# A change to a kernel

A Trainium2 kernel in raw Bass. Each change is traced through the code before it is run; then its result is given, and at the end why.

## The inputs

From the reference program:

~~~python
kernel_name = 'mk_perceiver_d2_seqx_r8_b15bf7'
~~~

The reference program's inputs, by name, type and shape:

~~~text
x: float32 [1, 64, 128]
ctx_1024: float32 [1, 6272, 128]
L0_xattn_Wq: float32 [128, 128]
L0_xattn_bq: float32 [128]
L0_xattn_Wk: float32 [128, 128]
L0_xattn_bk: float32 [128]
L0_xattn_Wv: float32 [128, 128]
L0_xattn_bv: float32 [128]
L0_xattn_Wo: float32 [128, 128]
L0_xattn_bo: float32 [128]
L0_attn_Wq: float32 [16, 64, 128]
L0_attn_bq: float32 [16, 64]
L0_attn_Wk: float32 [16, 64, 128]
L0_attn_bk: float32 [16, 64]
L0_attn_Wv: float32 [16, 64, 128]
L0_attn_bv: float32 [16, 64]
L0_attn_proj: float32 [1024, 128]
L0_ffn_router_w: float32 [128, 8]
L0_ffn_w1: float32 [8, 128, 128]
L0_ffn_w2: float32 [8, 128, 128]
L0_ffn_shared_gate_up: float32 [128, 256]
L0_ffn_shared_down: float32 [128, 128]
L0_ffn_shared_gate_w: float32 [128, 1]
L1_xattn_Wq: float32 [128, 128]
L1_xattn_bq: float32 [128]
L1_xattn_Wk: float32 [128, 128]
L1_xattn_bk: float32 [128]
L1_xattn_Wv: float32 [128, 128]
L1_xattn_bv: float32 [128]
L1_xattn_Wp: float32 [128, 128]
L1_xattn_bp: float32 [128]
L1_xattn_q_gamma: float32 [8]
L1_xattn_q_beta: float32 [8]
L1_xattn_k_gamma: float32 [8]
L1_xattn_k_beta: float32 [8]
L1_attn_qkv_w: float32 [384, 128]
L1_attn_qkv_b: float32 [384]
L1_attn_proj_w: float32 [128, 128]
L1_attn_proj_b: float32 [128]
L1_ffn_gate_w: float32 [128, 32]
L1_ffn_shared_gate_w: float32 [128, 256]
L1_ffn_shared_up_w: float32 [128, 256]
L1_ffn_shared_down_w: float32 [256, 128]
L1_ffn_routed_gate_w: float32 [32, 128, 256]
L1_ffn_routed_up_w: float32 [32, 128, 256]
L1_ffn_routed_down_w: float32 [32, 256, 128]
~~~

## The kernel

This version passes the check below. Parts that the changes do not touch are left out, as marked.

~~~python
from contextlib import ExitStack
import numpy as np
import concourse.bass as bass
from concourse import mybir
F32 = mybir.dt.float32
F32R = mybir.dt.float32r
U32 = mybir.dt.uint32
ALU = mybir.AluOpType
ACT = mybir.ActivationFunctionType
AX = mybir.AxisListType.X
P = 128
T = 64
D = 128
S = 6272
H = 16
DH = D // H
# ... lines 17 to 21 left out
BT = 4
NB = -(-NT // BT)
CW = BT * P
AUG = DH + 1
SH = 16
SD = 64
NP_ = SH // 2
E0, E1 = 8, 32
F0, F1 = 128, 256
EW = 3 * F1
# ... lines 32 to 36 left out
CTX_PIECES = [0, 512, 1536, 3072, 4608, S]
MAXN = 2 * NB
# ... lines 39 to 44 stand in the diff
    l, g = divmod(G, NG)
    return l * (NB + (NG - 1) * MAXN) + (NB + (g - 1) * MAXN if g else 0)
def width(c):
    return min(CW, S - c * CW)
def tiles(i):
# ... lines 50 to 55 stand in the diff
        ("w1", P, (E0 + 2) * F0), ("w2", P, E0 * D), ("sdown0", P, D), ("router0", P, E0 + 1)]
CONST = [("ident", P, P), ("avg", P, P), ("sel", P, 2 * AUG), ("fold", P, T), ("hmask", QROWS, HG),
         ("headmask", P, H), ("causal", P, T), ("iota", P, E1), ("cos", T, DH), ("sin", T, DH),
         ("qgb", QROWS, 2), ("kgb", P, 2), ("x", T, D)]
ROWS = [("bv0", T, D), ("bo0", T, D), ("bv1", T, D), ("bp1", T, D), ("bproj1", T, D), ("bqkv1", T, 3 * D)]
SMALL1 = [("wv1", P, D), ("wp1", P, D), ("wproj1", P, D), ("gate1", P, E1)]
RAW1 = [("wk1", P, D), ("wq1", P, D), ("cen", P, P), ("cen3", P, NG * QROWS), ("bk1", P, 1), ("bq1x3", QROWS, NG)]
TAIL1 = [("wqkv1", P, 3 * D), ("sgu1", P, 2 * F1), ("sdown1", P, 2 * D)]
# ... lines 64 to 67 left out
assert (E1 - NEAR) * EW <= words("early") + words("late")
def perceiver(nc, ctxT, packs, experts, out):
    with ExitStack() as ctx:
        def sb(name, shape, dt=F32):
            return ctx.enter_context(nc.sbuf_tensor(name, shape, dt))
        def sem(name):
            return ctx.enter_context(nc.semaphore(name))
        ps = ctx.enter_context(nc.psum_tensor("ps", [P, 8, 512], F32))
        arena = sb("arena", [P, 3 * S])
        ctx_sb, khi, klo = arena[:, 0:S], arena[:, S:2 * S], arena[:, 2 * S:3 * S]
        kst = sb("kst", [P, 2, S], F32R)
        qst = sb("qst", [P, NG, GQ], F32R)
        vaug = sb("vaug", [P, NT, H, AUG])
        prob = sb("prob", [P, 2, BT * GQ])
        w0 = sb("w0", [P, words("early") + words("late")])
        consts = sb("consts", [P, words("const")])
        rows = sb("rows", [T, words("rows")])
        small1 = sb("small1", [P, words("small1")])
# ... lines 86 to 91 stand in the diff
        yT2 = sb("yT2", [P, 2 * T])
        attT = sb("attT", [P, T])
        avsb = sb("avsb", [P, GQ])
        eps_col = sb("eps_col", [P, 1])
        mx = sb("mx", [P, 2, NB])
        mneg = sb("mneg", [P, 2])
        mhl = sb("mhl", [P, 2, 2])
        st6 = sb("st6", [T, 6])
        mv = sb("mv", [T, 2])
        lnv = sb("lnv", [T, 1])
        rstd = sb("rstd", [T, 1])
        stat = sb("stat", [P, 4 * 16])
        idx8 = sb("idx8", [P, 8], U32)
        view = {}
# ... lines 106 to 113 left out
        ident = view["ident"]
        yT = yT2[:, 0:T]
        x = view["x"]
        flat = prob.rearrange("p a b -> p (a b)")
        q_a, q_b = scratch[:, 0:256], scratch[:, 256:512]
        sa_q, sa_k, sa_s = flat[:, 0:1024], flat[:, 1024:1536], flat[:, 1536:2048]
        sa_pT, sa_v = flat[:, 0:1024], scratch[:, 0:1024]
        s1_qkv, s1_r = scratch[0:T, 0:3 * D], scratch[0:T, 3 * D:7 * D]
        SL = (E0 + 2) // 2
        f0_sig, f0_h, f0_hT = (flat[:, k * SL * F0:(k + 1) * SL * F0] for k in range(3))
# ... lines 124 to 132 stand in the diff
        in_ctx = [sem(f"in_ctx{i}") for i in range(len(CTX_PIECES) - 1)]
        in_stack = [[sem(f"in_stack{s}{k}") for k in range(len(KC))] for s in range(2)]
        in_exp = [sem(f"in_exp{i}") for i in range(3)]
        zeroed = sem("zeroed")
        v_ones = sem("v_ones")
        ones_set = sem("ones_set")
        k_proj = sem("k_proj")
        k_full = sem("k_full")
        k_split = sem("k_split")
        k_sq = sem("k_sq")
# ... lines 143 to 149 stand in the diff
        max_made = sem("max_made")
        max_read = sem("max_read")
        shift_cols = sem("shift_cols")
        shift_rows = sem("shift_rows")
        shift_ready = sem("shift_ready")
        scores_done = sem("scores_done")
        exp_done = sem("exp_done")
        av_done = sem("av_done")
        acc_copied = sem("acc_copied")
        o_ready = sem("o_ready")
# ... lines 160 to 166 stand in the diff
            return once[name]
        block = ctx.enter_context(nc.Block())
        @block.sync
        def _(sp):
# ... lines 171 to 174 left out
            def stack(l, g, k):
                G = NG * l + g
                b0, b1 = KC[k]
                a, b = b0 * CW, min(b1 * CW, S)
                sp.wait_ge(k_split, l * NB + min(b1, NB))
                if G >= 2:
                    sp.wait_ge(scores_done, NB * (G - 2) + b1)
                for r, src in ((0, khi), (1, khi), (2, klo)):
# ... lines 183 to 210 left out
            load_experts(1, NEAR, E1)
# ... lines 212 to 222 left out
            sp.wait_ge(ev("out_ready"), 1)
            sp.dma_start(out, x).then_inc(out_stored, 16)
            sp.wait_ge(out_stored, 16)
        @block.gpsimd
        def _(pool):
            nc.gpsimd.memset(vaug[:, :, :, DH], 1.0).then_inc(v_ones, 1)
            pool.wait_ge(v_ones, 1)
# ... lines 230 to 248 stand in the diff
            def link(ins):
                n[0] += 1
                ins.then_inc(act_step, 1)
                act.wait_ge(act_step, n[0])
            nc.scalar.preload_act_table_set("natural_log_exp_and_others")
# ... lines 254 to 259 left out
            def keys0(c):
                a, b = c * CW, c * CW + width(c)
                act.wait_ge(k_proj, c + 1)
# ... lines 263 to 274 stand in the diff
                        v = (c - 1) % 2
                        a, b = (c - 1) * CW, (c - 1) * CW + width(c - 1)
                        act.wait_ge(k_var, c)
                        link(nc.scalar.activation(khi[:, a:b], ps[:, 2 + v, 0:b - a], ACT.Ln, bias=eps_col[:, 0:1]))
                        nc.scalar.activation(khi[:, a:b], khi[:, a:b], ACT.Exp, scale=-0.5).then_inc(k_rstd, 1)
                    key_step[0] = c + 1
            def exps(l):
                for g in range(NG):
                    for i in range(NB):
# ... lines 284 to 288 left out
                        b0 = 2 * (B % 2)
                        nc.scalar.activation(prob[:, B % 2, 0:w],
# ... lines 291 to 299 stand in the diff
            for c in range(-KEYS_AHEAD, NB):
                if c + KEYS_AHEAD < NB:
# ... lines 302 to 304 left out
            exps(0)
            act.wait_ge(ev("l1_weights"), 1)
# ... lines 307 to 322 stand in the diff
            nc.scalar.activation(stat[:, 10:11], ps[:, 6, E0:E0 + 1], ACT.Tanh, scale=0.5).then_inc(ev("ffn0_exp"), 1)
            act.wait_ge(ev("ffn0_hidden"), 1)
# ... lines 325 to 333 stand in the diff
            for c in range(NB):
                v_out(1, c)
            exps(1)
            norm_std("ln4")
# ... lines 338 to 347 stand in the diff
            def link(ins):
                n[0] += 1
                ins.then_inc(dve_step, 1)
                dve.wait_ge(dve_step, n[0])
# ... lines 352 to 364 stand in the diff
                qv = q_b[0:QROWS, :].rearrange("p (g q) -> p g q", g=NG)
                for h in range(HG):
                    last = V.tensor_scalar(qst[0:QROWS, :, h * T:(h + 1) * T], qv, view["hmask"][:, h:h + 1], None, ALU.mult)
                last.then_inc(q_ready, 1)
            def max_chunk(G, m):
                k, p = m // 2, m % 2
                dve.wait_ge(max_made, max_count(G) + m + 1)
                V.reduce_max(mx[:, p, k:k + 1], ps[:, 4 + m % 2, 0:width(k)], AX).then_inc(max_read, 1)
            def max_pair(G, k):
                dve.wait_ge(max_made, max_count(G) + k + 1)
                b0 = 4 + 2 * (k % 2)
                V.tensor_reduce(mx[:, :, k], ps[:, b0:b0 + 2, 0:width(k)], AX, ALU.max).then_inc(max_read, 1)
            def shift(G):
                dve.wait_ge(max_read, max_count(G + 1))
                link(V.tensor_reduce(mneg[:, :], mx[:, :, :], AX, ALU.max))
                link(V.tensor_scalar(mneg[:, :], mneg[:, :], -1.0, None, ALU.mult))
                link(V.tensor_copy(mhl[:, :, 0].bitcast(F32R), mneg[:, :]))
                V.tensor_tensor(mhl[:, :, 1].bitcast(F32R), mneg[:, :], mhl[:, :, 0], ALU.subtract).then_inc(shift_cols, 1)
# ... lines 383 to 385 left out
            def copy_acc(G):
                dve.wait_ge(av_done, NB * (G + 1))
                if G >= 1:
# ... lines 389 to 402 stand in the diff
                dve.wait_ge(k_full, c + 1)
                V.scalar_tensor_tensor(klo[:, a:b], ps[:, c % 2, 0:width(c)], view["bk0"], khi[:, a:b],
                                       ALU.add, ALU.subtract).then_inc(k_split, 1)
            def cross(l):
                G0 = NG * l
                for k in range(NB):
                    if l == 0 and k + KEYS_AHEAD < NB:
                        split(k + KEYS_AHEAD)
# ... lines 411 to 415 left out
                for g in range(NG):
                    for i in range(NB):
# ... lines 418 to 427 left out
                        if G == 0 and i == 1:
# ... lines 429 to 434 stand in the diff
                            V.tensor_copy(wq1c[:, :], ps[:, 7, 0:NG * QROWS]).then_inc(ev("l1_weights"), 1)
                copy_acc(G0 + NG - 1)
            def cross_out(l, bv, bo, tag):
                dve.wait_ge(o_ready, NG * (l + 1))
                o = ps[0:T, 7, 0:H * AUG].rearrange("p (h a) -> p h a", a=AUG)
                link(V.reciprocal(stat[0:T, 0:H], o[:, :, DH]))
                att = y[:, :].rearrange("p (h a) -> p h a", a=DH)
                link(V.tensor_tensor(att, o[:, :, 0:DH], stat[0:T, 0:H].unsqueeze(2).to_broadcast([T, H, DH]), ALU.mult))
                V.tensor_tensor(y[:, :], y[:, :], bv, ALU.add).then_inc(ev(f"{tag}_att"), 1)
                link(V.tensor_tensor(x, x, bo, ALU.add))
                dve.wait_ge(ev(f"{tag}_attps"), 1)
                V.tensor_copy(attT[:, :], ps[:, 6, 0:T]).then_inc(ev(f"{tag}_attT"), 1)
                dve.wait_ge(ev(f"{tag}_proj"), 1)
                link(V.tensor_tensor(x, ps[0:T, 6, 128:256], x, ALU.add))
            def softmax(tag, bnk):
                s3 = sa_s[:].rearrange("p (j k) -> p j k", k=T)
                mask = view["causal"].unsqueeze(1).to_broadcast([P, 8, T])
                dve.wait_ge(ev(f"{tag}_scores"), 1)
                link(V.tensor_tensor(s3, ps[:, bnk, :].rearrange("p (j k) -> p j k", k=T), mask, ALU.add))
                link(V.tensor_reduce(stat[:, 0:8], s3, AX, ALU.max))
                V.tensor_tensor(s3, s3, stat[:, 0:8].unsqueeze(2).to_broadcast([P, 8, T]),
                                ALU.subtract).then_inc(ev(f"{tag}_shifted"), 1)
                dve.wait_ge(ev(f"{tag}_exp"), 1)
                link(V.tensor_reduce(stat[:, 8:16], s3, AX, ALU.add))
                link(V.reciprocal(stat[:, 8:16], stat[:, 8:16]))
                V.tensor_tensor(s3, s3, stat[:, 8:16].unsqueeze(2).to_broadcast([P, 8, T]),
                                ALU.mult).then_inc(ev(f"{tag}_probs"), 1)
# ... lines 462 to 469 left out
            split(0)
            split(1)
            dve.wait_ge(ev("q0_ps"), 1)
            link(V.tensor_tensor(q_a[0:QROWS, :].rearrange("p (g q) -> p g q", g=NG),
                                 ps[0:QROWS, 6, 256:256 + NG * T].rearrange("p (g q) -> p g q", g=NG),
                                 view["bq0x3"].unsqueeze(2).to_broadcast([QROWS, NG, T]), ALU.add))
            stack_queries()
            for c in range(2, KEYS_AHEAD):
                split(c)
# ... lines 479 to 481 left out
            norm("ln1")
# ... lines 483 to 485 left out
            for hh in range(2):
                r = slice(64 * hh, 64 * hh + 64)
                V.tensor_tensor(q3[r, :, r], ps[r, 4, :].rearrange("p (j q) -> p j q", q=T),
# ... lines 489 to 497 stand in the diff
            dve.wait_ge(ev("sa0_proj"), 1)
            link(V.scalar_tensor_tensor(x, ps[0:T, 7, 0:D], SD ** -0.5, x, ALU.mult, ALU.add))
            norm("ln2", 2)
            dve.wait_ge(ev("ffn0_logits"), 1)
            lg = stat[:, 16:16 + E0]
            link(V.tensor_copy(lg, ps[:, 6, 0:E0]))
            link(V.max(stat[:, 24:32], lg))
            V.tensor_scalar(stat[:, 8:9], stat[:, 24:25], -1.0, None, ALU.mult).then_inc(ev("ffn0_negmax"), 1)
            link(V.max_index(idx8[:, :], stat[:, 24:32], lg))
            link(V.tensor_copy(stat[:, 32:34], idx8[:, 0:2]))
            link(V.tensor_scalar(stat[:, 40:48], view["iota"][:, 0:E0], stat[:, 32:33], None, ALU.is_equal))
            link(V.scalar_tensor_tensor(stat[:, 40:48], view["iota"][:, 0:E0], stat[:, 33:34], stat[:, 40:48],
                                        ALU.is_equal, ALU.add))
            dve.wait_ge(ev("ffn0_exp"), 1)
            link(V.reciprocal(stat[:, 9:10], stat[:, 9:10]))
            wt = stat[:, 56:56 + SL]
            V.scalar_tensor_tensor(wt[0:T, :], stat[0:T, 0:SL], stat[0:T, 9:10], stat[0:T, 40:40 + SL],
                                   ALU.mult, ALU.mult)
            V.scalar_tensor_tensor(wt[T:P, 0:E0 - SL], stat[T:P, SL:E0], stat[T:P, 9:10], stat[T:P, 40 + SL:48],
                                   ALU.mult, ALU.mult)
            V.tensor_scalar(wt[T:P, SL - 2:SL - 1], stat[T:P, 10:11], 0.5, 0.5, ALU.mult, ALU.add)
            dve.wait_ge(ev("ffn0_sig"), 1)
            link(V.tensor_scalar(f0_sig[:], f0_sig[:], 0.5, 0.5, ALU.mult, ALU.add))
            hid = ps[:, 4:6, :].rearrange("p a b -> p (a b)")
            link(V.tensor_tensor(f0_h[:], hid[:, 0:SL * F0], f0_sig[:], ALU.mult))
            up = slice((SL - 1) * F0, SL * F0)
            shared = slice((SL - 2) * F0, (SL - 1) * F0)
            link(V.tensor_tensor(f0_h[T:P, shared], hid[T:P, up], f0_h[T:P, shared], ALU.mult))
            h3 = f0_h[:].rearrange("p (s f) -> p s f", f=F0)
# ... lines 527 to 541 stand in the diff
                                 bq1c[0:QROWS, :].unsqueeze(2).to_broadcast([QROWS, NG, T]), ALU.add))
            V.tensor_tensor(q_b[0:QROWS, :], q_a[0:QROWS, :], q_a[0:QROWS, :], ALU.mult).then_inc(ev("q1_sq"), 1)
            dve.wait_ge(ev("q1_std"), 1)
            link(V.tensor_tensor(q_a[0:QROWS, :], q_a[0:QROWS, :], q_b[0:QROWS, :], ALU.mult))
# ... lines 546 to 552 stand in the diff
            dve.wait_ge(ev("sa1_qkv"), 1)
            link(V.tensor_tensor(s1_qkv, ps[0:T, 4, 0:3 * D], view["bqkv1"], ALU.add))
            qk = s1_qkv[:, 0:2 * D].rearrange("p (h a) -> p h a", a=DH)
# ... lines 556 to 558 left out
            V.tensor_tensor(r1, qk, view["cos"].unsqueeze(1).to_broadcast([T, 2 * H, DH]), ALU.mult)
            V.tensor_tensor(r2[:, :, 0:half], qk[:, :, half:DH],
                            view["sin"][:, 0:half].unsqueeze(1).to_broadcast([T, 2 * H, half]), ALU.mult)
            link(V.tensor_tensor(r2[:, :, half:DH], qk[:, :, 0:half],
                                 view["sin"][:, half:DH].unsqueeze(1).to_broadcast([T, 2 * H, half]), ALU.mult))
            V.tensor_tensor(s1_r[:, 0:2 * D], s1_r[:, 0:2 * D], s1_r[:, 2 * D:4 * D], ALU.add).then_inc(ev("sa1_rope"), 1)
            link(V.tensor_tensor(x, x, view["bproj1"], ALU.add))
            dve.wait_ge(ev("sa1_qkT"), 1)
            V.tensor_copy(attT[:, :], ps[:, 7, 0:T])
            V.tensor_tensor(sa_q[:].rearrange("p (h k) -> p h k", k=T),
                            ps[:, 7, T:2 * T].unsqueeze(1).to_broadcast([P, H, T]),
                            view["headmask"].unsqueeze(2).to_broadcast([P, H, T]), ALU.mult).then_inc(ev("sa1_qk"), 1)
# ... lines 571 to 574 left out
            V.tensor_copy(attT[:, :], ps[:, 6, 0:T]).then_inc(ev("sa1_oTs"), 1)
            dve.wait_ge(ev("sa1_proj"), 1)
            link(V.tensor_tensor(x, ps[0:T, 6, 128:256], x, ALU.add))
            norm("ln5")
            dve.wait_ge(ev("ffn1_logits"), 1)
            lg = stat[0:T, 16:16 + E1]
            link(V.tensor_copy(lg, ps[0:T, 6, 0:E1]))
# ... lines 582 to 640 stand in the diff
                    for i in range(len(in_ctx)):
                        if CTX_PIECES[i] <= a < CTX_PIECES[i + 1]:
                            pe.wait_ge(in_ctx[i], 16)
                if c >= 2:
                    pe.wait_ge(k_split if l == 0 else k_sq, c - 1)
                one(ps[:, c % 2, 0:width(c)], w, ctx_sb[:, a:b]).then_inc(k_proj, 1)
            def var_chunk(c):
                a, b = c * CW, c * CW + width(c)
                pe.wait_ge(k_sq, c + 1)
                if c >= 2:
                    pe.wait_ge(k_rstd, c - 1)
                one(ps[:, 2 + c % 2, 0:width(c)], view["avg"], khi[:, a:b]).then_inc(k_var, 1)
            def v_chunk(l, c, w):
                if c >= 2:
                    pe.wait_ge(v_set, l * NB + c - 1)
                for t in range(tiles(c)):
                    for hh in range(2):
                        a = (BT * c + t) * P + 64 * hh
                        last = one(ps[64 * hh:64 * hh + 64, 2 + c % 2, t * D:(t + 1) * D], ctx_sb[:, a:a + 64], w)
                last.then_inc(v_proj, 1)
            def stack_there(G, k):
                for j, (b0, b1) in enumerate(KC):
                    if b0 == k:
                        pe.wait_ge(in_stack[G % 2][j], 48 * (G // 2 + 1))
            def max_scores(G, k, p, bnk):
                a, b = k * CW, k * CW + width(k)
                return one(ps[:, bnk, 0:width(k)], qst[:, G % NG, p * P:(p + 1) * P], kst[:, G % 2, a:b])
# ... lines 668 to 681 left out
            def shift(G):
                pe.wait_ge(shift_cols, G + 1)
                for p in range(2):
                    last = one(ps[QROWS:KROWS, 7, 256 + p * P:256 + (p + 1) * P], mhl[:, p, :], ident)
                last.then_inc(shift_rows, 1)
            def scores(G, i):
# ... lines 688 to 697 left out
            def weighted(G, i):
# ... lines 699 to 703 left out
                for t in range(tiles(i)):
                    for p in range(2):
                        h = HG * g + 2 * p
                        last = one(ps[32 * t:32 * t + 2 * AUG, 6, p * P:(p + 1) * P],
# ... lines 708 to 711 left out
            def gather(G):
                g = G % NG
                pe.wait_ge(acc_copied, G + 1)
                for h in range(HG):
                    c = (HG * g + h) * AUG
                    last = one(ps[0:T, 7, c:c + AUG], avsb[:, h * T:(h + 1) * T],
                               view["sel"][:, (h % 2) * AUG:(h % 2 + 1) * AUG])
                last.then_inc(o_ready, 1)
            def cross(l):
# ... lines 721 to 724 left out
                for g in range(NG):
                    G = G0 + g
                    for i in range(NB):
                        n = LEAD + 2 * (g * NB + i)
                        scores(G, i)
# ... lines 730 to 741 left out
                        if G == 0 and i == 0:
                            pe.wait_ge(in_pack["raw1"], 16)
                            one(ps[:, 7, 0:D], view["wk1"], view["cen"])
                            one(ps[:, 7, D:D + 1], view["cen"], view["bk1"])
                            one(ps[0:QROWS, 7, D + 1:D + 1 + NG], view["cen"][0:QROWS, 0:QROWS],
                                view["bq1x3"]).then_inc(ev("l1_wkps"), 1)
                        if G == 0 and i == 3:
                            pe.wait_ge(ev("l1_wk"), 1)
                            one(ps[:, 7, 0:NG * QROWS], view["wq1"], view["cen3"]).then_inc(ev("l1_wqps"), 1)
                weighted(G0 + NG - 1, NB - 1)
                gather(G0 + NG - 1)
            def cross_out(w, tag):
                pe.wait_ge(ev(f"{tag}_att"), 1)
                nc.tensor.transpose(ps[:, 6, 0:T], y[:, :], ident[0:T, 0:T]).then_inc(ev(f"{tag}_attps"), 1)
                pe.wait_ge(ev(f"{tag}_attT"), 1)
                one(ps[0:T, 6, 128:256], attT[:, :], w).then_inc(ev(f"{tag}_proj"), 1)
            def turn_probs(tag, steps=0):
                pe.wait_ge(ev(f"{tag}_probs"), 1)
                pt = ps[0:T, 4:6, :].rearrange("p a b -> p (a b)")
# ... lines 761 to 767 stand in the diff
            pe.wait_ge(in_pack["early"], 16)
# ... lines 769 to 771 left out
            for g in range(NG):
                last = one(ps[0:QROWS, 6, 256 + g * T:256 + (g + 1) * T], view["wq0x3"][:, g * QROWS:(g + 1) * QROWS], yT[:, :])
# ... lines 774 to 785 left out
            pe.wait_ge(v_set, NB)
# ... lines 787 to 802 stand in the diff
            last.then_inc(ev("sa0_scores"), 1)
# ... lines 804 to 845 stand in the diff
            pe.wait_ge(ev("q1_sq"), 1)
            one(ps[0:QROWS, 6, 256:256 + NG * T], view["avg"][0:QROWS, 0:QROWS], q_b[0:QROWS, :]).then_inc(ev("q1_var"), 1)
            pe.wait_ge(k_rstd, NB)
# ... lines 849 to 859 left out
            yT_of("ln4")
            pe.wait_ge(in_pack["tail1"], 16)
            one(ps[0:T, 4, 0:3 * D], yT[:, :], view["wqkv1"]).then_inc(ev("sa1_qkv"), 1)
            pe.wait_ge(ev("sa1_rope"), 1)
            for k in range(2):
                last = nc.tensor.transpose(ps[:, 7, k * T:(k + 1) * T], s1_r[:, k * D:(k + 1) * D], ident[0:T, 0:T])
            last.then_inc(ev("sa1_qkT"), 1)
            pe.wait_ge(ev("sa1_qk"), 1)
            for hh in range(2):
                last = one(ps[64 * hh:64 * hh + 64, 6, :], attT[:, :], sa_q[:, hh * 512:(hh + 1) * 512])
            last.then_inc(ev("sa1_scores"), 1)
            turn_probs("sa1")
            for h in range(H):
                hh, j = h // 8, h % 8
                last = one(ps[0:T, 7, h * DH:(h + 1) * DH], sa_pT[0:T, j * P + hh * T:j * P + hh * T + T],
# ... lines 875 to 877 left out
            nc.tensor.transpose(ps[:, 6, 0:T], y[:, :], ident[0:T, 0:T]).then_inc(ev("sa1_oT"), 1)
            pe.wait_ge(ev("sa1_oTs"), 1)
# ... lines 880 to 917 stand in the diff
    same = (head[:, None] == head[None, :]).astype(np.float32) / DH
    cen = np.eye(P, dtype=np.float32) - same
    c["ident"] = np.eye(P, dtype=np.float32)
# ... lines 921 to 925 left out
    c["fold"] = (np.arange(P)[:, None] % T == np.arange(T)[None, :]).astype(np.float32)
# ... lines 927 to 930 left out
    c["iota"] = np.tile(np.arange(E1, dtype=np.float32), (P, 1))
# ... lines 932 to 940 left out
def _layout(i):
# ... lines 942 to 948 left out
    for n, m in (("wqa", "Wq"), ("wka", "Wk"), ("wva", "Wv")):
        a[n] = i["L0_attn_" + m].reshape(SH * SD, D).T
# ... lines 951 to 967 left out
    a["kgb"] = np.stack([np.tile(i["L1_xattn_k_gamma"], H), np.tile(i["L1_xattn_k_beta"], H)], axis=1)
# ... lines 969 to 997 left out
~~~

## The check

Each version is built for the chip and then run in the instruction-level simulator with its race detector on. The run must end, and the outputs must be finite and agree with the reference within bounds. A version can fail by a data race, a semaphore race, a deadlock, NaN or inf, wrong values, a read of memory that it has not written, or a refusal by the build. The simulator fills memory that was never written with NaN and refuses most reads of bytes that still belong to an earlier tile. The race detector takes semaphore waits and drains, with what follows from them, as order. Queue order serves between TensorE's matmuls and transposes, except in the row-tile case below; on another engine it does not order a compute instruction's write after an earlier compute instruction's read, whatever the distance. It also counts as data races, when nothing orders them, two engines on one PSUM bank and 32-partition quadrant, reads included; two matmuls from different row tiles of one tiling mode into one bank and quadrant; and two Pool instructions in which different Q7 cores both read or both write the same 16 partitions, the cores being counted from each operand's start partition. A wait on an engine's compute instruction covers its earlier compute instructions. Most reads of SBUF or PSUM bytes last written under another tensor's name are refused, padding included.

## Change 1, to the kernel above

~~~diff
--- before.py
+++ after.py
@@ -39,6 +39,10 @@
 LEAD = 4
 KEYS_AHEAD = 6
 SHIFT_AT = NB - LEAD // 2
+STEPS = NB + 1
+DONE = {"out": 2, "ln1": 3, "qk": 5, "v": 7, "probs": 7, "z": 8, "ln2": 9, "ffn": 12, "h": 13, "ln3": STEPS}
+ACT_DONE = {"ln1": 2, "v": 5, "exp": 5, "ln2": 8, "ffn": 9, "ln3": 13}
+HI_DONE = {"scores": 3, "z": 6, "h": 10, "y": 11}
 def v_schedule(c):
     return range(min(NB, max(0, c - 2) + max(0, c - 11)), min(NB, max(0, c - 1) + max(0, c - 10)))
 def max_count(G):
@@ -50,6 +54,7 @@
     return min(BT, NT - i * BT)
 def max_stream(G0, a, b):
     return [(G0 + 1 + n // MAXN, n % MAXN) for n in range(a, min(b, (NG - 1) * MAXN))]
+HE_CHUNKS = [(0, 2), (2, 8), (8, 16), (16, 24), (24, E1)]
 EARLY = [("wk0", P, D), ("wv0", P, D), ("bk0", P, 1), ("wq0x3", P, NG * QROWS), ("bq0x3", QROWS, NG), ("wo0", P, D)]
 LATE = [("wqa", P, SH * SD), ("wka", P, SH * SD), ("wva", P, SH * SD), ("proja", P, NP_ * D),
         ("bqa", P, NP_), ("bka", P, NP_), ("bva", P, SH),
@@ -86,6 +91,7 @@
         wk1c = sb("wk1c", [P, D])
         wq1c = sb("wq1c", [P, NG * QROWS])
         bk1c = sb("bk1c", [P, 1])
+        bk1g = sb("bk1g", [P, 1])
         bq1c = sb("bq1c", [P, NG])
         scratch = sb("scratch", [P, 1024])
         y = sb("y", [T, D])
@@ -124,9 +130,8 @@
         vflat = vaug.rearrange("p t h a -> p (t h a)")
         f1_mask, f1_x, f1_h1 = (vflat[:, k * E1 * T:(k + 1) * E1 * T].rearrange("p (e q) -> p e q", e=E1) for k in range(3))
         f1_he = (f1_x, f1_h1)
-        f1_gu, f1_sig, f1_h, f1_hT = flat[:, 0:512], flat[:, 512:768], flat[:, 768:1024], flat[:, 1024:1280]
-        y2 = flat[:, 1280:1408]
-        f1_bc = flat[0:T, 1408:1664].rearrange("p (k c) -> p k c", k=2)
+        f1_u, f1_sig, f1_h = (flat[0:T, k * 2 * F1:(k + 1) * 2 * F1].rearrange("p (w f) -> p w f", w=2) for k in range(3))
+        f1_hT, y2, f1_row = flat[:, 1536:1792], flat[:, 1792:1920], flat[:, 1920:1984]
         def expert(e):
             return arena[:, e * EW:(e + 1) * EW] if e < NEAR else w0[:, (e - NEAR) * EW:(e - NEAR + 1) * EW]
         in_pack = {n: sem("in_" + n) for n in PACKS}
@@ -143,7 +148,6 @@
         k_var = sem("k_var")
         k_rstd = sem("k_rstd")
         k_scaled = sem("k_scaled")
-        k_aff = sem("k_aff")
         v_proj = sem("v_proj")
         v_set = sem("v_set")
         q_ready = sem("q_ready")
@@ -160,7 +164,14 @@
         dve_step = sem("dve_step")
         act_step = sem("act_step")
         out_stored = sem("out_stored")
+        ln_var = sem("ln_var")
+        ln_std = sem("ln_std")
+        ln_y = sem("ln_y")
+        ln_ps = sem("ln_ps")
+        ln_yT = sem("ln_yT")
         once = {}
+        def nth(tag):
+            return int(tag[2:]) + 1
         def ev(name):
             if name not in once:
                 once[name] = sem(name)
@@ -230,19 +241,12 @@
             for s in range(2):
                 nc.gpsimd.memset(kst[QROWS:P, s, :].bitcast(F32), 1.0).then_inc(ones_set, 1)
                 pool.wait_ge(ones_set, s + 1)
-            def split(c):
-                a, b = c * CW, c * CW + width(c)
-                pool.wait_ge(k_full, NB + c + 1)
-                nc.gpsimd.tensor_tensor(klo[:, a:b], klo[:, a:b], khi[:, a:b], ALU.subtract).then_inc(k_split, 1)
             pool.wait_ge(av_done, NG * NB)
             nc.gpsimd.memset(flat[:, 0:1024], 0.0).then_inc(ev("qbd_zero"), 1)
-            for c in range(NB + 1):
-                if c < NB:
-                    a, b = c * CW, c * CW + width(c)
-                    pool.wait_ge(k_rstd, c + 1)
-                    nc.gpsimd.tensor_tensor(klo[:, a:b], klo[:, a:b], khi[:, a:b], ALU.mult).then_inc(k_scaled, 1)
-                if c >= 1:
-                    split(c - 1)
+            for c in range(NB):
+                a, b = c * CW, c * CW + width(c)
+                pool.wait_ge(k_rstd, c + 1)
+                nc.gpsimd.tensor_tensor(klo[:, a:b], klo[:, a:b], khi[:, a:b], ALU.mult).then_inc(k_scaled, 1)
         @block.scalar
         def _(act):
             n = [0]
@@ -263,12 +267,13 @@
                 nc.scalar.activation(khi[:, a:b].bitcast(F32R), ps[:, c % 2, 0:width(c)], ACT.Identity,
                                      bias=view["bk0"]).then_inc(k_full, 1)
             key_step = [0]
-            def key_steps(n):
-                for c in range(key_step[0], min(key_step[0] + n, NB + 1)):
+            def keys_until(n):
+                for c in range(key_step[0], n):
                     if c < NB:
                         a, b = c * CW, c * CW + width(c)
                         act.wait_ge(k_proj, NB + c + 1)
-                        nc.scalar.activation(klo[:, a:b], ps[:, c % 2, 0:width(c)], ACT.Identity, bias=bk1c[:, 0:1])
+                        nc.scalar.activation(klo[:, a:b], ps[:, c % 2, 0:width(c)], ACT.Identity, bias=bk1g[:, 0:1],
+                                             scale=view["kgb"][:, 0:1])
                         nc.scalar.activation(khi[:, a:b], ps[:, c % 2, 0:width(c)], ACT.Square,
                                              bias=bk1c[:, 0:1]).then_inc(k_sq, 1)
                     if c >= 1:
@@ -291,9 +296,9 @@
                                              ps[:, b0:b0 + 2, :].rearrange("p a b -> p (a b)")[:, 0:w],
                                              ACT.Exp, scale=XSCALE).then_inc(exp_done, 1)
             def norm_std(tag):
-                act.wait_ge(ev(f"{tag}_var"), 1)
+                act.wait_ge(ln_var, nth(tag))
                 link(nc.scalar.activation(lnv[:, 0:1], mv[:, 1:2], ACT.Ln, bias=eps_col[0:T, 0:1]))
-                nc.scalar.activation(rstd[:, 0:1], lnv[:, 0:1], ACT.Exp, scale=-0.5).then_inc(ev(f"{tag}_std"), 1)
+                nc.scalar.activation(rstd[:, 0:1], lnv[:, 0:1], ACT.Exp, scale=-0.5).then_inc(ln_std, 1)
             act.wait_ge(ev("eps_set"), 1)
             norm_std("ln0")
             act.wait_ge(in_pack["early"], 16)
@@ -307,16 +312,18 @@
             for s in range(2):
                 for k in range(len(KC)):
                     act.wait_ge(in_stack[s][k], 48 * 2)
-            key_steps(1)
+            keys_until(ACT_DONE["ln1"])
             norm_std("ln1")
-            key_steps(3)
+            keys_until(ACT_DONE["v"])
+            act.wait_ge(ev("sa0_shifted"), 1)
+            nc.scalar.activation(sa_s[:], sa_s[:], ACT.Exp, scale=SD ** -0.5).then_inc(ev("sa0_exp"), 1)
+            keys_until(ACT_DONE["exp"])
             act.wait_ge(ev("sa0_v"), 1)
             nc.scalar.activation(sa_v[0:T, :], ps[0:T, 4:6, :].rearrange("p a b -> p (a b)"),
                                  ACT.Copy).then_inc(ev("sa0_vs"), 1)
-            act.wait_ge(ev("sa0_shifted"), 1)
-            nc.scalar.activation(sa_s[:], sa_s[:], ACT.Exp, scale=SD ** -0.5).then_inc(ev("sa0_exp"), 1)
-            key_steps(4)
+            keys_until(ACT_DONE["ln2"])
             norm_std("ln2")
+            keys_until(ACT_DONE["ffn"])
             nc.scalar.preload_act_table_set("exp_and_others")
             act.wait_ge(ev("ffn0_negmax"), 1)
             nc.scalar.activation(stat[:, 0:E0], ps[:, 6, 0:E0], ACT.Exp, bias=stat[:, 8:9], accum_out=stat[:, 9:10])
@@ -325,9 +332,9 @@
             nc.scalar.activation(f0_sig[:], ps[:, 4:6, :].rearrange("p a b -> p (a b)")[:, 0:SL * F0],
                                  ACT.Tanh, scale=0.5).then_inc(ev("ffn0_sig"), 1)
             nc.scalar.preload_act_table_set("natural_log_exp_and_others")
-            key_steps(4)
+            keys_until(ACT_DONE["ln3"])
             norm_std("ln3")
-            key_steps(NB + 1)
+            keys_until(STEPS)
             act.wait_ge(ev("q1_var"), 1)
             link(nc.scalar.activation(q_b[0:QROWS, :], ps[0:QROWS, 6, 256:256 + NG * T], ACT.Ln, bias=eps_col[0:QROWS, 0:1]))
             nc.scalar.activation(q_b[0:QROWS, :], q_b[0:QROWS, :], ACT.Exp, scale=-0.5).then_inc(ev("q1_std"), 1)
@@ -338,10 +345,14 @@
             act.wait_ge(ev("sa1_shifted"), 1)
             nc.scalar.activation(sa_s[:], sa_s[:], ACT.Exp, scale=DH ** -0.5).then_inc(ev("sa1_exp"), 1)
             norm_std("ln5")
+            nc.scalar.preload_act_table_set("exp_and_others")
             act.wait_ge(ev("top1"), 1)
-            nc.scalar.activation(stat[0:T, 8:9], stat[0:T, 0:1], ACT.Exp, scale=-1.0).then_inc(ev("top1_exp"), 1)
-            act.wait_ge(ev("gu_folded"), 1)
-            nc.scalar.activation(f1_sig, ps[:, 5, 0:F1], ACT.Exp, scale=-1.0).then_inc(ev("ffn1_sig"), 1)
+            nc.scalar.activation(stat[0:T, 8:9], stat[0:T, 0:1], ACT.Tanh, scale=0.5).then_inc(ev("top1_tanh"), 1)
+            act.wait_ge(ev("ffn1_shared"), 1)
+            nc.scalar.activation(f1_sig[:, 1, :], ps[0:T, 5, 0:F1], ACT.Tanh, scale=0.5).then_inc(ev("shared_tanh"), 1)
+            act.wait_ge(ev("top1_score"), 1)
+            act.wait_ge(ev("ffn1_gu"), 1)
+            nc.scalar.activation(f1_sig[:, 0, :], ps[0:T, 4, 0:F1], ACT.Tanh, scale=stat[0:T, 11:12]).then_inc(ev("ffn1_sig"), 1)
         @block.vector
         def _(dve):
             n = [0]
@@ -352,13 +363,13 @@
             V = nc.vector
             def norm(tag, copies=1):
                 link(V.bn_stats(st6[:, :], x))
-                V.bn_aggr(mv[:, :], st6[:, :]).then_inc(ev(f"{tag}_var"), 1)
-                dve.wait_ge(ev(f"{tag}_var"), 1)
-                dve.wait_ge(ev(f"{tag}_std"), 1)
-                V.tensor_scalar(y[:, :], x, mv[:, 0:1], rstd[:, 0:1], ALU.subtract, ALU.mult).then_inc(ev(f"{tag}_y"), 1)
-                dve.wait_ge(ev(f"{tag}_ps"), 1)
+                V.bn_aggr(mv[:, :], st6[:, :]).then_inc(ln_var, 1)
+                dve.wait_ge(ln_var, nth(tag))
+                dve.wait_ge(ln_std, nth(tag))
+                V.tensor_scalar(y[:, :], x, mv[:, 0:1], rstd[:, 0:1], ALU.subtract, ALU.mult).then_inc(ln_y, 1)
+                dve.wait_ge(ln_ps, nth(tag))
                 V.tensor_copy(yT2[:, 0:copies * T].rearrange("p (c t) -> p c t", t=T),
-                              ps[:, 7, 0:T].unsqueeze(1).to_broadcast([P, copies, T])).then_inc(ev(f"{tag}_yT"), 1)
+                              ps[:, 7, 0:T].unsqueeze(1).to_broadcast([P, copies, T])).then_inc(ln_yT, 1)
             def stack_queries():
                 link(V.tensor_copy(q_b[0:QROWS, :].bitcast(F32R), q_a[0:QROWS, :]))
                 link(V.tensor_tensor(q_b[GC:2 * GC, :].bitcast(F32R), q_a[GC:2 * GC, :], q_b[GC:2 * GC, :], ALU.subtract))
@@ -389,14 +400,15 @@
                     dve.wait_ge(o_ready, G)
                 V.tensor_copy(avsb[:, :], ps[:, 6, 0:GQ]).then_inc(acc_copied, 1)
             key_step = [0]
-            def key_steps(n):
-                for c in range(key_step[0], min(key_step[0] + n, NB)):
+            def keys_until(n):
+                for c in range(key_step[0], min(n, NB)):
                     a, b = c * CW, c * CW + width(c)
                     dve.wait_ge(k_scaled, c + 1)
-                    V.tensor_scalar(klo[:, a:b], klo[:, a:b], view["kgb"][:, 0:1], view["kgb"][:, 1:2],
-                                    ALU.mult, ALU.add).then_inc(k_aff, 1)
-                    dve.wait_ge(k_aff, c + 1)
-                    V.tensor_copy(khi[:, a:b].bitcast(F32R), klo[:, a:b]).then_inc(k_full, 1)
+                    V.tensor_scalar(khi[:, a:b].bitcast(F32R), klo[:, a:b], view["kgb"][:, 1:2], None,
+                                    ALU.add).then_inc(k_full, 1)
+                    dve.wait_ge(k_full, NB + c + 1)
+                    V.scalar_tensor_tensor(klo[:, a:b], klo[:, a:b], view["kgb"][:, 1:2], khi[:, a:b],
+                                           ALU.add, ALU.subtract).then_inc(k_split, 1)
                     key_step[0] = c + 1
             def split(c):
                 a, b = c * CW, c * CW + width(c)
@@ -429,6 +441,7 @@
                             dve.wait_ge(ev("l1_wkps"), 1)
                             V.tensor_copy(wk1c[:, :], ps[:, 7, 0:D])
                             V.tensor_copy(bk1c[:, :], ps[:, 7, D:D + 1])
+                            V.tensor_tensor(bk1g[:, :], ps[:, 7, D:D + 1], view["kgb"][:, 0:1], ALU.mult)
                             V.tensor_copy(bq1c[0:QROWS, :], ps[0:QROWS, 7, D + 1:D + 1 + NG]).then_inc(ev("l1_wk"), 1)
                         if G == 0 and i == 4:
                             dve.wait_ge(ev("l1_wqps"), 1)
@@ -489,9 +502,9 @@
                                 view["bqa"][r].unsqueeze(2).to_broadcast([64, NP_, T]), ALU.add)
             V.tensor_tensor(sa_k[:].rearrange("p (j q) -> p j q", q=T), ps[:, 5, :].rearrange("p (j q) -> p j q", q=T),
                             view["bka"].unsqueeze(2).to_broadcast([P, NP_, T]), ALU.add).then_inc(ev("sa0_qk"), 1)
-            key_steps(2)
+            keys_until(HI_DONE["scores"])
             softmax("sa0", 6)
-            key_steps(3)
+            keys_until(HI_DONE["z"])
             dve.wait_ge(ev("sa0_z"), 1)
             V.tensor_tensor(sa_k[:].rearrange("p (h q) -> p h q", h=SH), ps[:, 6, :].rearrange("p (h q) -> p h q", h=SH),
                             view["bva"].unsqueeze(2).to_broadcast([P, SH, T // 2]), ALU.add).then_inc(ev("sa0_zT"), 1)
@@ -527,15 +540,16 @@
             V.tensor_tensor(h3[0:T, SL - 1, :], h3[0:T, SL - 1, :], wt[0:T, SL - 1:SL].to_broadcast([T, F0]), ALU.mult)
             V.tensor_tensor(h3[:, 0:SL - 1, :], h3[:, 0:SL - 1, :], wt[:, 0:SL - 1].unsqueeze(2).to_broadcast([P, SL - 1, F0]),
                             ALU.mult).then_inc(ev("ffn0_h"), 1)
-            key_steps(2)
+            keys_until(HI_DONE["h"])
             dve.wait_ge(ev("ffn0_hT"), 1)
             V.tensor_copy(f0_hT[:, (SL - 1) * F0:(SL - 1) * F0 + T], ps[:, 6, 64:64 + T])
             V.tensor_copy(f0_hT[:, 0:(SL - 1) * F0], ps[:, 7, :]).then_inc(ev("ffn0_hTs"), 1)
-            key_steps(2)
+            keys_until(HI_DONE["y"])
             dve.wait_ge(ev("ffn0_y"), 1)
             link(V.tensor_tensor(x, ps[0:T, 4, 0:D], x, ALU.add))
             norm("ln3")
             V.memset(qst[QROWS:P, :, :].bitcast(F32), 0.0)
+            keys_until(NB)
             dve.wait_ge(ev("q1_ps"), 1)
             qa3 = q_a[0:QROWS, :].rearrange("p (g q) -> p g q", g=NG)
             link(V.tensor_tensor(qa3, ps[0:QROWS, 6, 0:NG * T].rearrange("p (g q) -> p g q", g=NG),
@@ -546,7 +560,6 @@
             link(V.tensor_scalar(q_a[0:QROWS, :], q_a[0:QROWS, :], view["qgb"][:, 0:1], view["qgb"][:, 1:2],
                                  ALU.mult, ALU.add))
             stack_queries()
-            key_steps(NB)
             cross(1)
             cross_out(1, view["bv1"], view["bp1"], "x1")
             norm("ln4")
@@ -582,59 +595,63 @@
             V.max(stat[0:T, 0:8], lg).then_inc(ev("top1"), 1)
             dve.wait_ge(ev("top1"), 1)
             link(V.max_index(idx8[0:T, :], stat[0:T, 0:8], lg))
-            link(V.tensor_copy(stat[0:T, 9:10], idx8[0:T, 0:1]))
-            dve.wait_ge(ev("top1_exp"), 1)
-            link(V.tensor_scalar(stat[0:T, 10:11], stat[0:T, 8:9], 1.0, None, ALU.add))
-            link(V.reciprocal(stat[0:T, 10:11], stat[0:T, 10:11]))
-            link(V.memset(f1_bc[:, :, :], 0.0))
-            V.tensor_scalar(f1_bc[:, 0, :], f1_bc[:, 0, :], stat[0:T, 9:10], None, ALU.add)
-            V.tensor_scalar(f1_bc[:, 1, :], f1_bc[:, 1, :], stat[0:T, 10:11], None, ALU.add).then_inc(ev("ffn1_bc"), 1)
-            dve.wait_ge(ev("ffn1_bcps"), 1)
-            link(V.tensor_tensor(attT[:, :], ps[:, 7, T:2 * T], yT[:, :], ALU.mult))
+            V.tensor_copy(stat[0:T, 9:10], idx8[0:T, 0:1]).then_inc(ev("top1_index"), 1)
+            dve.wait_ge(ev("index_row"), 1)
+            link(V.tensor_copy(f1_row, ps[:, 7, 0:T]))
+            for e in range(E1):
+                V.scalar_tensor_tensor(f1_x[:, e, :], f1_row, view["iota"][:, e:e + 1], yT[:, :],
+                                       ALU.is_equal, ALU.mult).then_inc(ev("ffn1_x"), 1)
+            dve.wait_ge(ev("top1_tanh"), 1)
+            link(V.tensor_scalar(stat[0:T, 10:11], stat[0:T, 8:9], 0.5, 0.5, ALU.mult, ALU.add))
+            V.tensor_scalar(stat[0:T, 11:12], stat[0:T, 10:11], 0.5, None, ALU.mult).then_inc(ev("top1_score"), 1)
+            link(V.tensor_tensor(stat[0:T, 12:13], stat[0:T, 10:11], stat[0:T, 10:11], ALU.mult))
+            dve.wait_ge(ev("shared_tanh"), 1)
+            V.tensor_copy(f1_u[:, 1, :], ps[T:P, 5, 0:F1])
+            link(V.tensor_scalar(f1_sig[:, 1, :], f1_sig[:, 1, :], 0.5, 0.5, ALU.mult, ALU.add))
+            link(V.tensor_tensor(f1_h[:, 1, :], ps[0:T, 5, 0:F1], f1_sig[:, 1, :], ALU.mult))
+            V.tensor_tensor(f1_h[:, 1, :], f1_h[:, 1, :], f1_u[:, 1, :], ALU.mult).then_inc(ev("shared_h"), 1)
             EC = 8
             for c in range(E1 // EC):
                 es = slice(c * EC, (c + 1) * EC)
-                link(V.tensor_tensor(f1_mask[:, es, :], ps[:, 7, 0:T].unsqueeze(1).to_broadcast([P, EC, T]),
-                                     view["iota"][:, es].unsqueeze(2).to_broadcast([P, EC, T]), ALU.is_equal))
-                V.tensor_tensor(f1_x[:, es, :], f1_mask[:, es, :], attT[:, :].unsqueeze(1).to_broadcast([P, EC, T]),
-                                ALU.mult).then_inc(ev("ffn1_x"), 1)
+                V.tensor_tensor(f1_mask[:, es, :], f1_row.unsqueeze(1).to_broadcast([P, EC, T]),
+                                view["iota"][:, es].unsqueeze(2).to_broadcast([P, EC, T]), ALU.is_equal)
             dve.wait_ge(ev("ffn1_gu"), 1)
-            V.tensor_copy(f1_gu, ps[:, 4, :]).then_inc(ev("ffn1_gus"), 1)
+            V.tensor_copy(f1_u[:, 0, :], ps[T:P, 4, 0:F1])
             dve.wait_ge(ev("ffn1_sig"), 1)
-            link(V.tensor_scalar(f1_sig, f1_sig, 1.0, None, ALU.add))
-            link(V.reciprocal(f1_sig, f1_sig))
-            link(V.tensor_tensor(f1_sig, ps[:, 5, 0:F1], f1_sig, ALU.mult))
-            V.tensor_tensor(f1_h, ps[:, 5, F1:2 * F1], f1_sig, ALU.mult).then_inc(ev("ffn1_h"), 1)
+            link(V.tensor_scalar(f1_sig[:, 0, :], f1_sig[:, 0, :], 0.5, 0.5, ALU.mult, ALU.add))
+            link(V.scalar_tensor_tensor(f1_h[:, 0, :], ps[0:T, 4, 0:F1], stat[0:T, 12:13], f1_sig[:, 0, :],
+                                        ALU.mult, ALU.mult))
+            V.tensor_tensor(f1_h[:, 0, :], f1_h[:, 0, :], f1_u[:, 0, :], ALU.mult).then_inc(ev("ffn1_h"), 1)
+            dve.wait_ge(ev("shared_hT"), 1)
+            V.tensor_copy(f1_hT[:, P:2 * P], ps[:, 6, P:2 * P]).then_inc(ev("shared_hTs"), 1)
             dve.wait_ge(ev("ffn1_hT"), 1)
-            link(V.tensor_copy(f1_hT, ps[:, 6, 0:2 * P]))
-            for c in range(E1 // EC):
-                es = slice(c * EC, (c + 1) * EC)
+            link(V.tensor_copy(f1_hT[:, 0:P], ps[:, 7, P:2 * P]))
+            for a, b in HE_CHUNKS:
                 for k in range(2):
-                    last = V.tensor_tensor(f1_he[k][:, es, :], f1_mask[:, es, :],
-                                           f1_hT[:, k * P + T:(k + 1) * P].unsqueeze(1).to_broadcast([P, EC, T]), ALU.mult)
+                    last = V.tensor_tensor(f1_he[k][:, a:b, :], f1_mask[:, a:b, :],
+                                           f1_hT[:, k * T:(k + 1) * T].unsqueeze(1).to_broadcast([P, b - a, T]), ALU.mult)
                 last.then_inc(ev("ffn1_he"), 1)
             dve.wait_ge(ev("ffn1_d"), 1)
-            V.tensor_copy(y2, ps[:, 4, 0:D]).then_inc(ev("ffn1_ds"), 1)
+            V.tensor_copy(y2, ps[:, 5, 0:D]).then_inc(ev("ffn1_ds"), 1)
             dve.wait_ge(ev("ffn1_out"), 1)
-            V.tensor_tensor(x, ps[0:T, 5, 0:D], x, ALU.add).then_inc(ev("out_ready"), 1)
+            V.tensor_tensor(x, ps[0:T, 4, 0:D], x, ALU.add).then_inc(ev("out_ready"), 1)
         @block.tensor
         def _(pe):
             mm = nc.tensor.matmul
             def one(out_, lhsT, rhs, start=True, stop=True):
                 return mm(out_, lhsT, rhs, start=start, stop=stop, skip_group_check=True)
             key_step = [0]
-            def key_steps(n):
-                for c in range(key_step[0], min(key_step[0] + n, NB + 1)):
+            def keys_until(n):
+                for c in range(key_step[0], n):
                     if c < NB:
                         key_chunk(1, c, wk1c[:, :])
                     if c >= 1:
                         var_chunk(c - 1)
                     key_step[0] = c + 1
-            def yT_of(tag, steps=0):
-                key_steps(steps)
-                pe.wait_ge(ev(f"{tag}_y"), 1)
-                nc.tensor.transpose(ps[:, 7, 0:T], y[:, :], ident[0:T, 0:T]).then_inc(ev(f"{tag}_ps"), 1)
-                pe.wait_ge(ev(f"{tag}_yT"), 1)
+            def yT_of(tag):
+                pe.wait_ge(ln_y, nth(tag))
+                nc.tensor.transpose(ps[:, 7, 0:T], y[:, :], ident[0:T, 0:T]).then_inc(ln_ps, 1)
+                pe.wait_ge(ln_yT, nth(tag))
             def key_chunk(l, c, w):
                 a, b = c * CW, c * CW + width(c)
                 if l == 0:
@@ -761,7 +778,7 @@
                 for j in range(8):
                     last = nc.tensor.transpose(pt[:, j * P:(j + 1) * P], sa_s[:, j * T:(j + 1) * T], ident)
                 last.then_inc(ev(f"{tag}_pT"), 1)
-                key_steps(steps)
+                keys_until(steps)
                 pe.wait_ge(ev(f"{tag}_pTs"), 1)
             pe.wait_ge(in_pack["const"], 16)
             yT_of("ln0")
@@ -787,16 +804,17 @@
             pe.wait_ge(v_ones, 1)
             pe.wait_ge(ones_set, 2)
             cross(0)
-            key_steps(2)
+            keys_until(DONE["out"])
             cross_out(view["wo0"], "x0")
-            yT_of("ln1", 1)
+            keys_until(DONE["ln1"])
+            yT_of("ln1")
             pe.wait_ge(in_pack["late"], 16)
             for w, bnk in (("wqa", 4), ("wka", 5)):
                 for h in range(SH):
                     last = one(ps[64 * (h % 2):64 * (h % 2) + 64, bnk, (h // 2) * T:(h // 2 + 1) * T],
                                view[w][:, h * SD:(h + 1) * SD], yT[:, :])
             last.then_inc(ev("sa0_q"), 1)
-            key_steps(1)
+            keys_until(DONE["qk"])
             pe.wait_ge(ev("sa0_qk"), 1)
             for j in range(NP_):
                 last = one(ps[:, 6, j * T:(j + 1) * T], sa_q[:, j * P:(j + 1) * P], sa_k[:, j * T:(j + 1) * T])
@@ -804,42 +822,45 @@
             for k in range(2):
                 last = one(ps[0:T, 4 + k, :], yT[:, :], view["wva"][:, k * 512:(k + 1) * 512])
             last.then_inc(ev("sa0_v"), 1)
-            key_steps(2)
+            keys_until(DONE["v"])
+            turn_probs("sa0", DONE["probs"])
             pe.wait_ge(ev("sa0_vs"), 1)
-            turn_probs("sa0", 1)
             for h in range(SH):
                 for u in range(2):
                     q0 = (h // 2) * P + (h % 2) * T
                     last = one(ps[64 * u:64 * u + 64, 6, h * (T // 2):(h + 1) * (T // 2)],
                                sa_v[0:T, h * SD:(h + 1) * SD], sa_pT[0:T, q0 + u:q0 + T:2])
             last.then_inc(ev("sa0_z"), 1)
-            key_steps(1)
+            keys_until(DONE["z"])
             pe.wait_ge(ev("sa0_zT"), 1)
             zT = sa_k[:].rearrange("p (s r) -> p r s", r=NP_)
             for r in range(NP_):
                 last = one(ps[0:T, 7, 0:D], zT[:, r, :], view["proja"][:, r * D:(r + 1) * D],
                            start=(r == 0), stop=(r == NP_ - 1))
             last.then_inc(ev("sa0_proj"), 1)
-            yT_of("ln2", 1)
+            keys_until(DONE["ln2"])
+            yT_of("ln2")
             one(ps[:, 6, 0:E0 + 1], yT2[:, :], view["router0"]).then_inc(ev("ffn0_logits"), 1)
             hid = ps[:, 4:6, :].rearrange("p a b -> p (a b)")
             for a, b in ((0, 512), (512, SL * F0)):
                 for hh in range(2):
                     last = one(hid[64 * hh:64 * hh + 64, a:b], yT[:, :], view["w1"][:, hh * SL * F0 + a:hh * SL * F0 + b])
             last.then_inc(ev("ffn0_hidden"), 1)
-            key_steps(3)
+            keys_until(DONE["ffn"])
             pe.wait_ge(ev("ffn0_h"), 1)
             nc.tensor.transpose(ps[:, 6, 64:64 + T], f0_h[0:T, (SL - 1) * F0:SL * F0], ident[0:T, 0:T])
             for k in range(SL - 1):
                 last = nc.tensor.transpose(ps[:, 7, k * P:(k + 1) * P], f0_h[:, k * F0:(k + 1) * F0], ident)
             last.then_inc(ev("ffn0_hT"), 1)
+            keys_until(DONE["h"])
             pe.wait_ge(ev("ffn0_hTs"), 1)
             for e in range(E0 + 1):
                 hh, k = e // SL, e % SL
                 last = one(ps[0:T, 4, 0:D], f0_hT[:, k * P + hh * T:k * P + hh * T + T],
                            view["w2"][:, e * D:(e + 1) * D] if e < E0 else view["sdown0"], start=(e == 0), stop=(e == E0))
             last.then_inc(ev("ffn0_y"), 1)
-            yT_of("ln3", 3)
+            keys_until(STEPS)
+            yT_of("ln3")
             for g in range(NG):
                 last = one(ps[0:QROWS, 6, g * T:(g + 1) * T], wq1c[:, g * QROWS:(g + 1) * QROWS], yT[:, :])
             last.then_inc(ev("q1_ps"), 1)
@@ -880,38 +901,41 @@
             one(ps[0:T, 6, 128:256], attT[:, :], view["wproj1"]).then_inc(ev("sa1_proj"), 1)
             yT_of("ln5")
             one(ps[0:T, 6, 0:E1], yT[:, :], view["gate1"]).then_inc(ev("ffn1_logits"), 1)
-            one(ps[0:T, 5, :], yT[:, :], view["sgu1"])
-            pe.wait_ge(ev("ffn1_bc"), 1)
-            for k in range(2):
-                last = one(ps[:, 7, k * T:(k + 1) * T], f1_bc[:, k, :], ident[0:T, 0:T])
-            last.then_inc(ev("ffn1_bcps"), 1)
+            for hh in range(2):
+                last = one(ps[64 * hh:64 * hh + 64, 5, 0:F1], yT[:, :], view["sgu1"][:, hh * F1:(hh + 1) * F1])
+            last.then_inc(ev("ffn1_shared"), 1)
+            pe.wait_ge(ev("top1_index"), 1)
+            one(ps[:, 7, 0:T], stat[0:T, 9:10].to_broadcast([T, P]), ident[0:T, 0:T]).then_inc(ev("index_row"), 1)
             for s in in_exp:
                 pe.wait_ge(s, 16)
             for e in range(E1):
-                if e % 8 == 0:
-                    pe.wait_ge(ev("ffn1_x"), e // 8 + 1)
-                o = 64 * (e % 2)
-                last = one(ps[o:o + 64, 4, :], f1_x[:, e, :], expert(e)[:, 0:2 * F1], start=(e < 2), stop=(e >= E1 - 2))
+                pe.wait_ge(ev("ffn1_x"), e + 1)
+                for hh in range(2):
+                    last = one(ps[64 * hh:64 * hh + 64, 4, 0:F1], f1_x[:, e, :], expert(e)[:, hh * F1:(hh + 1) * F1],
+                               start=(e == 0), stop=(e == E1 - 1))
             last.then_inc(ev("ffn1_gu"), 1)
-            pe.wait_ge(ev("ffn1_gus"), 1)
-            one(ps[64:128, 5, :], view["fold"], f1_gu).then_inc(ev("gu_folded"), 1)
+            pe.wait_ge(ev("shared_h"), 1)
+            for k in range(2):
+                last = nc.tensor.transpose(ps[:, 6, P + k * T:P + (k + 1) * T], f1_h[:, 1, k * P:(k + 1) * P], ident[0:T, 0:T])
+            last.then_inc(ev("shared_hT"), 1)
             pe.wait_ge(ev("ffn1_h"), 1)
             for k in range(2):
-                last = nc.tensor.transpose(ps[:, 6, k * P:(k + 1) * P], f1_h[:, k * P:(k + 1) * P], ident)
+                last = nc.tensor.transpose(ps[:, 7, P + k * T:P + (k + 1) * T], f1_h[:, 0, k * P:(k + 1) * P], ident[0:T, 0:T])
             last.then_inc(ev("ffn1_hT"), 1)
-            pe.wait_ge(ev("ffn1_he"), 1)
+            pe.wait_ge(ev("shared_hTs"), 1)
             for k in range(2):
-                one(ps[64 * k:64 * k + 64, 4, 0:D], f1_hT[:, k * P:k * P + T], view["sdown1"][:, k * D:(k + 1) * D],
+                one(ps[64 * k:64 * k + 64, 5, 0:D], f1_hT[:, P + k * T:P + (k + 1) * T], view["sdown1"][:, k * D:(k + 1) * D],
                     start=True, stop=False)
             for e in range(E1):
-                if e % 8 == 0:
-                    pe.wait_ge(ev("ffn1_he"), e // 8 + 1)
+                for c, (a, b) in enumerate(HE_CHUNKS):
+                    if a == e:
+                        pe.wait_ge(ev("ffn1_he"), c + 1)
                 for k in range(2):
-                    last = one(ps[64 * k:64 * k + 64, 4, 0:D], f1_he[k][:, e, :],
+                    last = one(ps[64 * k:64 * k + 64, 5, 0:D], f1_he[k][:, e, :],
                                expert(e)[:, 2 * F1 + k * D:2 * F1 + (k + 1) * D], start=False, stop=(e == E1 - 1))
             last.then_inc(ev("ffn1_d"), 1)
             pe.wait_ge(ev("ffn1_ds"), 1)
-            one(ps[0:T, 5, 0:D], view["fold"], y2).then_inc(ev("ffn1_out"), 1)
+            one(ps[0:T, 4, 0:D], view["fold"], y2).then_inc(ev("ffn1_out"), 1)
 def _constants():
     c = {}
     head = np.arange(P) // DH
~~~

### Trace

1. The hunks in order.
 - New step tables (`STEPS`, `DONE`, `ACT_DONE`, `HI_DONE`) and `HE_CHUNKS`.
 - New tile `bk1g`. The final FFN views in `flat` are laid out again.
 - `k_aff` goes; five shared `ln_*` semaphores arrive, with `nth`.
 - Pool loses its split and only scales `klo`.
 - ACT: `keys_until`, gamma folded into the key projection, `sa0_exp` moved ahead of `sa0_vs`, Tanh in the last FFN.
 - DVE: shared norm semaphores, beta add plus split, `bk1g`, last FFN rewritten.
 - PE: `keys_until`, `sa0_vs` wait moved behind `turn_probs`, last FFN rewritten over banks 4 to 7.

2. Sizes. D=128 and H=16 give DH=8. S=6272 gives 49 tiles, NB=13, STEPS=14. The queries fill `GQ`=2·128=256, so `flat` has 2·4·256=2048 columns. The new views are `f1_u` 0:512, `f1_sig` 512:1024, `f1_h` 1024:1536, `f1_hT` 1536:1792, `y2` 1792:1920 and `f1_row` 1920:1984. They are disjoint and inside. The three `vflat` views need 6144 of 49·16·9=7056 columns.

3. Shared norm semaphores. `nth("ln0")`=1 and `nth("ln5")`=6. Each has one incrementing engine, and norm k+1 starts only after DVE has passed `ln_ps` and `ln_std` of norm k. No count can be met by another norm's increment.

4. Key data in layer 1. ACT writes klo = gamma·k + bk1g, with `bk1g` = gamma·bk. Pool multiplies by rstd. DVE writes khi = klo+beta, waits `k_full` NB+c+1, then writes klo = (klo+beta)−khi. The algebra matches the old form. `k_full` is ACT's for the first 13 counts and DVE's after; DVE waited for all 13 in `split`. `k_split` is now DVE's throughout, and the DMA wait on it covers khi. `bk1g` is written before the DVE instruction that raises `l1_wk`, and ACT waits on the later `l1_weights`. `kgb` lies in the const pack with `x`, which DVE has used, so the same wait orders ACT's read of it.

5. Can the step tables deadlock? PE step c needs `k_sq` c−1 for the key chunk, then `k_sq` c and `k_rstd` c−2 for the variance. ACT step c needs `k_proj` 13+c+1 and `k_var` c.
 - First trips: PE 0 and 1 need only ACT step 0, and ACT's first two steps need only these.
 - PE up to 5 needs ACT steps 2 and 3, behind ln1, which PE's `yT_of` follows.
 - PE up to 7: step 6 runs `var_chunk(5)`, needing `k_sq` 6, from ACT step 5. ACT stops at 5 until `sa0_shifted` and `sa0_v`. PE has already issued `sa0_scores` and `sa0_v`, and DVE's `HI_DONE["scores"]`=3 needs only rstd 3, from ACT step 3. It moves.
 - ACT step 7 needs PE step 7, behind `sa0_z`; that needs probabilities and `sa0_vs`, both raised before ACT step 7.
 - DVE's 10 needs rstd 10, so `var_chunk(9)` at PE step 10.
 - DVE's 11 needs `var_chunk(10)`, PE step 11. ACT step 12 needs PE step 12, behind `ffn0_h`, which needs only earlier ACT work and DVE work before `HI_DONE["h"]`.
 - Last: PE step 13 needs `k_sq` 13 from ACT step 12. DVE's final 13 follows ln3, and ACT step 13 follows ln3 too.
 The chain always advances.

6. `turn_probs("sa0", ...)` writes banks 4 and 5 before `pe.wait_ge(ev("sa0_vs"), 1)`. Does it overwrite V while ACT copies `ps[0:T, 4:6, :]`? The `sa0_probs` wait covers only `sa0_exp`, which precedes the copy on ACT, so it does not help. But `keys_until(DONE["v"])`, just before, runs `var_chunk(5)` with `pe.wait_ge(k_sq, 6)`. ACT has raised `k_sq` only to 5 by `keys_until(ACT_DONE["v"])`; the second call with 5 is empty, so count 6 comes from step 5, behind the copy. A wait on ACT's instruction covers its earlier ones. The copy is therefore complete before the transposes, by that count alone.

7. Last FFN, index row. `stat[0:T, 9:10].to_broadcast([T, P])` against the 64×64 identity gives idx[q] on all 128 partitions, in bank 7. Its earlier content there was consumed before `ln_yT`. DVE copies it to `f1_row` with a link, then writes `f1_x[:, e, :]` for e=0..31, one increment each; PE waits e+1, so 1 through 32. Both tensor inputs start at partition 0.

8. Arithmetic. Score = 0.5·tanh(0.5·x)+0.5. ACT's scale is 0.5·score, so the rebuilt sigmoid is that of score·g. DVE multiplies g by score² (`stat` column 12), the sigmoid and u. This equals silu(score·g)·(score·u), the old scaled-input result. `stat` columns 16 to 47 hold the logits, clear of 8 to 12.

9. PSUM banks there. Bank 5: gate on partitions 0–63, up on 64–127; ACT reads after `ffn1_shared`, DVE after `shared_tanh`, and PE rewrites after `shared_hTs`. Bank 4: after `ffn1_gu`, ACT may read partitions 0–63 while DVE reads 64–127. The Trainium skill's PSUM page says different quadrants of one bank do not collide. DVE reads 0–63 only after `ffn1_sig`. The final fold follows `ffn1_ds`.
 Accumulation: `start=(e == 0)` for each half clears its own quadrants, so the halves do not disturb each other. Bank 6 holds the shared transpose and bank 7 the routed one, so DVE's copy from bank 6 never meets PE's next writes.

10. Same-engine hazards in SBUF. `f1_u[:, 1, :]` is followed by linked instructions before its read; `f1_u[:, 0, :]` and the masks likewise, a later link covering earlier instructions. `f1_x` is reused as `f1_he[0]` after DVE's `ffn1_gu` wait, so PE has finished reading. `f1_hT`'s shared half is raised by `shared_hTs`; its routed half is linked before the products. The `HE_CHUNKS` starts 0, 2, 8, 16, 24 meet counts 1 to 5.

11. Operands. Each new product has at most one PSUM tensor input. The copies from partitions 64–127 to 0–63 start on quadrant boundaries with 64 lanes. Tanh follows the preload of `exp_and_others`, which the Trainium skill's ScalarE page lists with tanh, and no Ln follows.

12. No cycle appears. The riskiest new access is the transpose into banks 4 and 5 ahead of `sa0_vs`, closed by `pe.wait_ge(k_sq, c + 1)` at c=5. A pass is forecast; some doubt remains for unprinted lines and the step-0 broadcast stationary operand.

Verdict before the run: it passes the check (chance of passing: 85 in 100).

### Result

The version passed the check.

## Why change 1 passed

A near version failed with a data race:

~~~text
PsumBankConflict: PSUM bank conflict (core 0): PE WRITE(ps) and the earlier DVE READ(ps) both use PSUM bank 6, partitions 0-31, and nothing orders them: the earlier instruction is DVE instruction #433 and engine PE is only synchronized with DVE instructions through #432.
Prior Instruction I-1690 : DVE TensorCopy wait:S[shared_hT]>=1 out=[dt.float32@prob_set+1664:[[2048, 128], [1, 128]]] in=[dt.float32@ps_set+3200:[[4096, 128], [1, 128]]]  update:S[shared_hTs]++1
[cut]
~~~

From that version to this one:

~~~diff
--- before.py
+++ after.py
@@ -164,5 +164,5 @@
         dve_step = sem("dve_step")
         act_step = sem("act_step")
-        out_stored = sem("out_stored"); dbgsem = sem("dbgsem"); dbg = nc.dram_tensor("dbg",(6,T,D),F32,kind="ExternalOutput").ap()
+        out_stored = sem("out_stored")
         ln_var = sem("ln_var")
         ln_std = sem("ln_std")
@@ -298,6 +298,4 @@
             def norm_std(tag):
                 act.wait_ge(ln_var, nth(tag))
-                act.dma_start(dbg[int(tag[2:])], x).then_inc(dbgsem, 16)
-                act.wait_ge(dbgsem, 16*(int(tag[2:])+1))
                 link(nc.scalar.activation(lnv[:, 0:1], mv[:, 1:2], ACT.Ln, bias=eps_col[0:T, 0:1]))
                 nc.scalar.activation(rstd[:, 0:1], lnv[:, 0:1], ACT.Exp, scale=-0.5).then_inc(ln_std, 1)
@@ -628,5 +626,5 @@
             V.tensor_copy(f1_hT[:, P:2 * P], ps[:, 6, P:2 * P]).then_inc(ev("shared_hTs"), 1)
             dve.wait_ge(ev("ffn1_hT"), 1)
-            link(V.tensor_copy(f1_hT[:, 0:P], ps[:, 6, 0:P]))
+            link(V.tensor_copy(f1_hT[:, 0:P], ps[:, 7, P:2 * P]))
             for a, b in HE_CHUNKS:
                 for k in range(2):
@@ -923,5 +921,5 @@
             pe.wait_ge(ev("ffn1_h"), 1)
             for k in range(2):
-                last = nc.tensor.transpose(ps[:, 6, k * T:(k + 1) * T], f1_h[:, 0, k * P:(k + 1) * P], ident[0:T, 0:T])
+                last = nc.tensor.transpose(ps[:, 7, P + k * T:P + (k + 1) * T], f1_h[:, 0, k * P:(k + 1) * P], ident[0:T, 0:T])
             last.then_inc(ev("ffn1_hT"), 1)
             pe.wait_ge(ev("shared_hTs"), 1)
~~~

The easiest place to break is the pair of transposed hidden blocks in the last FFN. PE transposes the shared block into `ps[:, 6, P + k * T:...]` and raises `shared_hT`. DVE copies it with `V.tensor_copy(f1_hT[:, P:2 * P], ps[:, 6, P:2 * P])`, raising `shared_hTs`. PE then waits only on `ffn1_h` before the routed transposes, and DVE raises `ffn1_h` before that copy, so the wait does not cover it.

In the near version the routed transposes wrote `ps[:, 6, k * T:(k + 1) * T]`: columns 0 to 127 of the same bank, disjoint from the copied 128 to 255. The message names PE's write and DVE's TensorCopy that waits on `shared_hT` and raises `shared_hTs`, on bank 6, partitions 0-31; PE was synchronized only through the instruction before the copy. PE's `shared_hTs` wait comes after those transposes.

Here they go to `ps[:, 7, P + k * T:...]`, with DVE's read moved to match. Bank 7's earlier reader, the `f1_row` copy, precedes `ffn1_h` on DVE and is covered by it. The PSUM page of the Trainium skill gives the rule: guard by bank and quadrant, not by address. The dump DMAs also differ, but the message does not involve them.

The trace in hindsight. The forecast was right. Step 9 decided it: "Bank 6 holds the shared transpose and bank 7 the routed one, so DVE's copy from bank 6 never meets PE's next writes." Step 12 ranked the `sa0_vs` reordering as riskiest; the near run points to the bank split instead. Step 6's closure holds on recount: ACT's calls up to the first `keys_until(5)` run steps 0 to 4 and raise `k_sq` to 5, the second call with 5 is empty, and count 6 comes from step 5, after the copy. The pass settles the doubt over the broadcast stationary operand for this check, and finds no race from the unprinted lines; it says nothing about a chip.

To carry over. When one engine evacuates a PSUM block while PE goes on to write the next, check that a wait PE has passed before that write covers that very read, or that the two use different banks or quadrants; disjoint columns of one bank do not separate them.
